# A change to a kernel

A Trainium2 kernel in raw Bass. Each change is traced through the code before it is run; then its result is given, and at the end why.

## The inputs

From the reference program:

~~~python
kernel_name = 'mk_lm_tower_d1_tok_ids2048_r4_72dcc9'
~~~

The reference program's inputs, by name, type and shape:

~~~text
x: int32 [32, 256]
L0_tok_weight: float32 [32000, 512]
L0_tok_extra: float32 [4, 512]
L0_attn_W_act: float32 [512, 1024]
L0_attn_W_val: float32 [512, 512]
L0_attn_W_rec: float32 [512, 1024]
L0_ffn_weight: float32 [512, 512]
L0_ffn_rram_variation: float32 [512, 512]
~~~

## The kernel

This version passes the check below. Parts that the changes do not touch are left out, as marked.

~~~python
from contextlib import ExitStack
import numpy as np
import concourse.bass as bass
from concourse import mybir
ALU = mybir.AluOpType
ACT = mybir.ActivationFunctionType
AX = mybir.AxisListType
F32 = mybir.dt.float32
F16 = mybir.dt.float16
I32 = mybir.dt.int32
P = 128
BATCH, SEQ, DIM, VOCAB, EXTRA = 32, 256, 512, 32000, 4
TOKENS = BATCH * SEQ
BLOCK = 512
NBLK = TOKENS // BLOCK
NSEQ = BLOCK // SEQ
TT = BLOCK // P
KT = DIM // P
PAIRS = KT // 2
SLOTS = 5
EPS = 1e-5
X_SCALE = 256.0
KV_SCALE = 2.0 ** 14
W_EXP = 12
EXP_MASK = 0x7F800000
TWO_PI = float(np.float32(2 * np.pi))
HALF_PI = float(np.float32(np.pi / 2))
PI_IN = 3.1415925
X_THRESHOLD, W_THRESHOLD, W_LEVEL = 0.33, 0.2, 0.6
D1, E, D3 = range(3)
ODD_FIRST = (1, 0, 3, 2)
def phase_steps():
    steps, total = np.zeros(SEQ, np.float32), 0.0
    for t in range(SEQ):
        want = ((t + 1) % 8) * np.pi / 4
        if want > np.pi:
            want -= 2 * np.pi
        steps[t] = np.float32(want - total)
        total += float(steps[t])
    return steps
def tower_kernel(nc, ids, table, w_act, w_val, w_rec, w_ffn, w_var, steps, out):
    with ExitStack() as ctx:
        def sb(name, shape, dt=F32):
            return ctx.enter_context(nc.sbuf_tensor(name, shape, dt))
        def sem(name):
            return ctx.enter_context(nc.semaphore(name))
        bank = [ctx.enter_context(nc.psum_tensor(f"bank{b}", [P, 512], F32)) for b in range(8)]
        step_row = sb("step_row", [P, SEQ])
        half = sb("half", [P, 2, TT])
        half_pi = sb("half_pi", [P, 1])
        rows = sb("rows", [P, TOKENS // P], I32)
        ones = sb("ones", [P, P])
        wact = [sb(f"wact_{n}", [P, 3, KT, DIM], F16) for n in ("hi", "lo")]
        wrec = [sb(f"wrec_{n}", [P, 3, KT, DIM], F16) for n in ("hi", "lo")]
        wval = [sb(f"wval_{n}", [P, KT, DIM], F16) for n in ("hi", "lo")]
        wffn = [sb(f"wffn_{n}", [P, KT, DIM], F16) for n in ("hi", "lo")]
        h = sb("h", [P, SLOTS, TT, DIM])
        xo = sb("xo", [P, NSEQ, DIM])
        xe = sb("xe", [P, NSEQ, DIM])
        xs = sb("xs", [P, NSEQ, DIM])
        x16 = [sb(f"x16_{n}", [P, 3, NSEQ, DIM], F16) for n in ("hi", "lo")]
        xT = [[sb(f"xT_{n}{b}", [P, 3, NSEQ, KT, P], F16) for n in ("hi", "lo")] for b in range(2)]
        chain = sb("chain", [P, 3, PAIRS, 2, BLOCK])
        z, ab, cd = [chain[:, n, :, :, :] for n in range(3)]
        kv = [sb(f"kv_{n}", [P, PAIRS, 2, BLOCK], F16) for n in ("hi", "lo")]
        r4 = sb("r4", [P, TT, DIM])
# ... lines 67 to 77 left out
        act_nat = chain[:, 0:2, :, :, :].rearrange("p n r c t -> p (n r c t)")
        act_sum = cd.rearrange("p r c t -> p (r c t)")
# ... lines 80 to 84 left out
        sign = wffn[1][:, :, :].rearrange("p k c -> p (k c)")
        def two_tap(nat):
            return nat.rearrange("p (k j c) -> p k j c", k=KT, j=2)
        d3_first = r4[:, 0:NSEQ, :]
        def by_k(flat):
            return flat.rearrange("p (k c) -> p k c", k=KT)
        ACT_W, REC_W, VAL_W, FFN_W = range(4)
        chunk_max = sb("chunk_max", [P, 2, KT])
        amax = sb("amax", [P, 4])
        amax_pos = sb("amax_pos", [P, 4])
        pow2 = sb("pow2", [P, 4])
        wscale = sb("wscale", [P, 4])
        unscale = sb("unscale", [P, 4])
        UNSCALE = [2.0 ** -W_EXP / X_SCALE] * 2 + [2.0 ** -W_EXP / KV_SCALE, 2.0 ** -W_EXP * 0.5]
        s_ids, s_ones, s_steps, s_woken = sem("s_ids"), sem("s_ones"), sem("s_steps"), sem("s_pow_woken")
        s_halfpi = sem("s_half_pi")
        s_const, s_zero, s_marked = sem("s_constants"), sem("s_shift_zeroed"), sem("s_banks_marked")
        s_wact = [sem(f"s_wact_loaded{k}") for k in range(KT)]
        s_wrec = [sem(f"s_wrec_loaded{k}") for k in range(KT)]
# ... lines 104 to 107 left out
        s_sc = [sem(f"s_scale_steps{w}") for w in range(4)]
        s_wsum, s_tap = [sem("s_act_sum"), sem("s_rec_sum")], sem("s_act_sum_pool")
        s_ve_even, s_rstd_even, s_nb_even = sem("s_ve_even"), sem("s_rstd_even"), sem("s_nbias_even")
        s_whi = [sem(f"s_w_hi{w}") for w in range(4)]
# ... lines 112 to 119 left out
        s_xo, s_xe, s_shift = sem("s_odd_rows"), sem("s_even_rows"), sem("s_shifted")
        s_d3, s_d1 = sem("s_d3"), sem("s_d1")
        s_hi = [sem(f"s_x_hi{n}") for n in range(3)]
        s_lo = [sem(f"s_x_lo{n}") for n in range(3)]
        s_xT = [[sem(f"s_xT{n}{a}") for a in range(2)] for n in range(3)]
# ... lines 125 to 141 left out
        LAST = NBLK - 1
        def has(j):
            return 0 <= j < NBLK
        @block.sync
        def _(sp):
            def load(nat, w, k, done):
                sp.dma_start(two_tap(nat)[:, k, :, :],
                             w.rearrange("(j k p) c -> k p j c", j=2, p=P)[k, :, :, :]).then_inc(done, 16)
            def shift(j):
                sp.wait_ge(s_xo, 2 * j + 2)
                if j > 0:
                    sp.wait_ge(s_d1, j)
                else:
                    sp.wait_ge(s_zero, 1)
                    sp.wait_ge(s_marked, 2)
                sp.dma_start(xs[1:113, :, :], xo[0:112, :, :]).then_inc(s_shift, 16)
                sp.dma_start(xs[113:128, :, :], xo[112:127, :, :]).then_inc(s_shift, 16)
            def x_transpose(j, kind, a):
                sp.wait_ge((s_hi, s_lo)[a][kind], j + 1)
                if j >= 2:
                    sp.wait_ge(s_rps, 4 * (j - 2) + 4)
                sp.dma_start_transpose(
                    xT[j % 2][a][:, kind, :, :, :].rearrange("p s k t -> p (s k) t"),
                    x16[a][:, kind, :, :].rearrange("p s c -> p (s c)")).then_inc(s_xT[kind][a], 16)
            def x_transposes(j):
                for kind in (E, D3, D1):
                    for a in range(2):
                        x_transpose(j, kind, a)
            def q_transpose(j, t):
                sp.wait_ge(s_q, 4 * j + t + 1)
                if j > 0:
                    sp.wait_ge(s_fps, 4 * (j - 1) + t + 1)
                sp.dma_start_transpose(qT[:, t, :, :], q[:, t, :]).then_inc(s_qT[t], 16)
            def store(j):
                sp.wait_ge(s_fin, 4 * j + 4)
                sp.dma_start(out_v[j, :, :, :],
                             h[:, j % SLOTS, :, :].rearrange("p (s e) d -> p s (e d)", e=2))\
                    .then_inc(s_out, 16)
            sp.dma_start(rows[:, :], ids[:, :]).then_inc(s_ids, 16)
            for k in range(KT):
                load(act_nat, w_act, k, s_wact[k])
            sp.dma_start(step_row[:, :], steps[:, :]).then_inc(s_steps, 16)
            x_transpose(0, E, 0)
            x_transpose(0, E, 1)
            shift(0)
            x_transpose(0, D3, 0)
            x_transpose(0, D3, 1)
            x_transpose(0, D1, 0)
            x_transpose(0, D1, 1)
            sp.dma_start(by_k(val_nat), w_val.rearrange("(k p) c -> p k c", p=P)).then_inc(s_wval, 16)
            for i in range(NBLK):
                if has(i + 1):
# ... lines 194 to 214 left out
        def _(pool):
            def gather(j):
                for t in (0, 2, 1, 3) if j == 0 else range(TT):
                    pool.indirect_dma_start(
                        h[:, j % SLOTS, t, :], None, table,
                        bass.IndirectOffsetOnAxis(ap=rows[:, TT * j + t:TT * j + t + 1], axis=0),
                    ).then_inc(s_first[t] if j == 0 else s_gath[j % SLOTS], 16)
            def inverse_std(j):
                pool.wait_ge(s_ve[0], j + 1)
                pool.wait_ge(s_xo, 2 * j)
                pool.wait_ge(s_xe, 2 * j)
                pool.tensor_tensor(rstd[:, :], ve[0][:, :], half[:, 0, :], ALU.pow).then_inc(s_rstd, 1)
            def plain_std(j):
                pool.wait_ge(s_ve[1], j + 1)
                pool.tensor_tensor(std[:, :], ve[1][:, :], half[:, 1, :], ALU.pow).then_inc(s_std, 1)
            pool.memset(xs[:, :, :], 0.0).then_inc(s_zero, 1)
            pool.memset(half[:, 0, :], -0.5).then_inc(s_const, 1)
            pool.memset(half[:, 1, :], 0.5).then_inc(s_const, 1)
            pool.wait_ge(s_const, 2)
            pool.tensor_tensor(std[:, :], half[:, 1, :], half[:, 1, :], ALU.pow).then_inc(s_woken, 1)
            pool.wait_ge(s_ids, 16)
            gather(0)
# ... lines 237 to 240 left out
            pool.wait_ge(s_ve_even, 1)
            pool.tensor_tensor(rstd[:, 0:TT:2], ve[0][:, 0:TT:2], half[:, 0, 0:TT:2], ALU.pow).then_inc(s_rstd_even, 1)
            pool.wait_ge(s_ve[0], 1)
            pool.tensor_tensor(rstd[:, 1:TT:2], ve[0][:, 1:TT:2], half[:, 0, 1:TT:2], ALU.pow).then_inc(s_rstd, 1)
            gather(1)
            for k in range(KT):
                pool.wait_ge(s_wrec[k], 16)
            pool.wait_ge(s_lo[D1], 1)
            pool.tensor_tensor(by_k(rec_sum), two_tap(rec_nat)[:, :, 0, :], two_tap(rec_nat)[:, :, 1, :],
                               ALU.add).then_inc(s_wsum[1], 1)
            inverse_std(1)
            for i in range(NBLK):
                if i == 0:
                    pool.wait_ge(s_wlo[REC_W], 3)
                    for a in range(2):
                        pool.wait_ge(s_xT[D1][a], 32)
                    pool.dma_start(by_k(ffn_nat), w_ffn.rearrange("(k p) c -> p k c", p=P)).then_inc(s_wffn, 16)
                    gather(2)
                    pool.wait_ge(s_wlo[VAL_W], 1)
                    pool.dma_start(by_k(var_nat), w_var.rearrange("(k p) c -> p k c", p=P)).then_inc(s_wvar, 16)
                    gather(3)
                if i == 2:
# ... lines 263 to 276 left out
        def _(pe):
            PARTS = ((0, 0), (0, 1), (1, 0))
            MOVING_LO_LAST = ((0, 0), (1, 0), (0, 1))
            WEIGHT_LO_FIRST_BLOCK = ((0, 0), (0, 1), (1, 0))
            FINISH = (WEIGHT_LO_FIRST_BLOCK[-1], MOVING_LO_LAST[-1])
            WEIGHT_LO_LAST = ((0, 0), (0, 1), (1, 0))
            def act_part(i, p, kind, e, a, b, two):
                c = 2 * p + two
                dst = bank[4 + 2 * p + e][:, two * SEQ:(two + 1) * SEQ]
                for k in range(KT):
                    ins = pe.matmul(dst.rearrange("p (s t) -> p s t", s=NSEQ),
                                    wact[a][:, kind, k, c * P:(c + 1) * P],
                                    xT[i % 2][b][:, kind, :, k, :],
                                    start=(kind == E and two == 0 and a == 0 and b == 0 and k == 0),
                                    stop=(kind != E and two == 1 and (a, b) == FINISH[i > 0] and k == KT - 1),
                                    skip_group_check=True)
                return ins
            def act_term(i, p, kind, e):
                for two in range(2):
                    for a, b in MOVING_LO_LAST:
                        if two == 0 and p == 0 and a == 0:
                            pe.wait_ge(s_xT[kind][b], 16 * (i + 1))
                        ins = act_part(i, p, kind, e, a, b, two)
                return ins
            def first_act_term(kind, e, n_hi, n_lo, done):
                for a, b in WEIGHT_LO_FIRST_BLOCK:
                    if a == 0:
                        pe.wait_ge(s_xT[kind][b], 16)
                        pe.wait_ge(s_whi[ACT_W], n_hi)
                    else:
                        pe.wait_ge(s_wlo[ACT_W], n_lo)
                    for p in range(PAIRS):
                        if kind == D3 and a == 0 and b == 0:
                            pe.wait_ge(s_acopy, p + 1)
                        act_part(0, p, kind, e, a, b, 0)
                        ins = act_part(0, p, kind, e, a, b, 1)
                        if a == 1:
                            ins.then_inc(done, 1)
            def bound(w):
                pe.wait_ge(s_amax[w], 1)
                pe.matmul(bank[w % 3][:, 0:1], ones[:, :], amax[:, w:w + 1], start=True, stop=True)\
                    .then_inc(s_bound[w], 1)
            def act_shared(i):
                for p in range(PAIRS):
                    pe.wait_ge(s_rsig, 4 * (i - 1) + 2 * p + 2)
                    act_term(i, p, E, 0).then_inc(s_ashare, 1)
            def act_rest(i, p):
                pe.wait_ge(s_acopy, 2 * i + p + 1)
                act_term(i, p, D3, 1).then_inc(s_aps, 1)
                if i == 2 and p == 1:
                    pe.wait_ge(s_t, 1)
                    bound(FFN_W)
                act_term(i, p, D1, 0).then_inc(s_aps, 1)
# ... lines 330 to 340 left out
            def rec_product(i):
                for s in range(NSEQ):
                    pe.wait_ge(s_z, 4 * i + 2 * s + 2)
                    rec_term(i, s, E, 0, 1).then_inc(s_rshare, 1)
                for s in range(NSEQ):
                    pe.wait_ge(s_rcopy, 2 * i + s + 1)
                    rec_term(i, s, D3, 1, 2).then_inc(s_rps, 1)
                    rec_term(i, s, D1, 0, 3).then_inc(s_rps, 1)
# ... lines 349 to 362 left out
            def ffn_product(j, t):
# ... lines 364 to 368 left out
                for k in range(KT):
                    for b in (0, 1):
                        ins = pe.matmul(bank[t + 4 * (j == LAST)][:, :], qT[:, t, k, :], wffn[b][:, k, :],
                                        start=(n == 0), stop=(n == 2 * KT - 1))
                        n += 1
                ins.then_inc(s_fps, 1)
            pe.wait_ge(s_zero, 1)
            for b in (5, 7):
                pe.matmul(bank[b][:, :], xs[:, 0, 0:P // 2].bitcast(F16), xs[:, 1, 0:DIM // 2].bitcast(F16),
                          start=True, stop=True).then_inc(s_marked, 1)
            pe.wait_ge(s_ones, 1)
            bound(ACT_W)
            first_act_term(E, 0, 2, 2, s_ashare)
            first_act_term(D3, 1, 4, 3, s_aps_odd)
            bound(REC_W)
            first_act_term(D1, 0, 5, 4, s_aps_even)
# ... lines 385 to 414 left out
        def _(act):
            def load(nat, w, k, done):
                act.dma_start(two_tap(nat)[:, k, :, :],
                              w.rearrange("(j k p) c -> k p j c", j=2, p=P)[k, :, :, :]).then_inc(done, 16)
            def weight_hi(w, dst, src):
                act.activation(dst, src, ACT.Identity, scale=wscale[:, w:w + 1]).then_inc(s_whi[w], 1)
            def norm(j, t, dst, done):
                act.activation(dst, h[:, j % SLOTS, t, :], ACT.Identity,
                               bias=nbias[:, t:t + 1], scale=rstd[:, t:t + 1]).then_inc(done, 1)
            def norm_odd(j):
                act.wait_ge(s_nb, j + 1)
                if j > 0:
                    act.wait_ge(s_lo[D3], j)
                for s in range(NSEQ):
                    norm(j, 2 * s + 1, xo[:, s, :], s_xo)
            def norm_even(j):
                if j > 0:
                    act.wait_ge(s_lo[D1], j)
                for s in range(NSEQ):
                    norm(j, 2 * s, xe[:, s, :], s_xe)
            def x_hi(j, kind):
                src, ready, count = {E: (xe, s_xe, 2 * j + 2), D3: (xo, s_d3, j + 1), D1: (xe, s_d1, j + 1)}[kind]
                if j == 0 and kind == D3:
                    src = d3_first
                act.wait_ge(ready, count)
                if j > 0:
                    act.wait_ge(s_xT[kind][0], 16 * j)
                act.activation(x16[0][:, kind, :, :], src[:, :, :], ACT.Copy).then_inc(s_hi[kind], 1)
            def act_copy(i, p):
                act.wait_ge(s_ashare, 2 * i + p + 1)
                if i == 0:
                    act.wait_ge(s_marked, p + 1)
                act.activation(bank[5 + 2 * p][:, :], bank[4 + 2 * p][:, :], ACT.Copy).then_inc(s_acopy, 1)
            def rec_copy(i, s):
                act.wait_ge(s_rshare, 2 * i + s + 1)
                act.activation(bank[5 + 2 * s][:, :], bank[4 + 2 * s][:, :], ACT.Copy).then_inc(s_rcopy, 1)
            def z_sigmoid(i, n):
                p, e = n // 2, 1 - n % 2
# ... lines 453 to 461 left out
            def squares(j):
                flat = r4[:, :, :]
                act.wait_ge(s_rsig, 4 * j + 4)
                act.activation(flat, flat, ACT.Square).then_inc(s_r2, 1)
                act.wait_ge(s_r2, j + 1)
                act.activation(flat, flat, ACT.Square).then_inc(s_r4, 1)
            def kv_hi(j):
                act.wait_ge(s_parts, 2 * j + 2)
                if j > 0:
                    act.wait_ge(s_vps, 4 * j)
                act.activation(kv[0].rearrange("p r c (m e q) -> p (r c m) e q", m=NSEQ, e=2),
                               z.rearrange("p r c (m q e) -> p (r c m) e q", m=NSEQ, e=2),
                               ACT.Copy).then_inc(s_kvhi, 2)
            def pair_kv_hi(j, r):
                act.wait_ge(s_parts, 2 * j + r + 1)
                if r == 0 and j > 0:
                    act.wait_ge(s_vps, 4 * j)
                act.activation(kv[0][:, r, :, :].rearrange("p c (m e q) -> p (c m) e q", m=NSEQ, e=2),
                               z[:, r, :, :].rearrange("p c (m q e) -> p (c m) e q", m=NSEQ, e=2),
                               ACT.Copy).then_inc(s_kvhi, 1)
            def last_squares(half):
                flat = r4[:, 2 * half:2 * half + 2, :]
                act.wait_ge(s_rsig, 4 * LAST + 2 * half + 2)
                act.activation(flat, flat, ACT.Square).then_inc(s_r2, 1)
                act.wait_ge(s_r2, LAST + half + 1)
                act.activation(flat, flat, ACT.Square).then_inc(s_r4, 1)
            def modulus_exp(i):
                act.wait_ge(s_mod, 4 * i + 4)
                act.activation(ab[:, :, 1, :], ab[:, :, 1, :], ACT.Exp, scale=0.5).then_inc(s_exp, 1)
            def z_square(i):
                act.wait_ge(s_zc, 2 * i + 2)
                act.activation(ab, z, ACT.Square).then_inc(s_sq, 1)
            def logarithms(i):
                act.preload_act_table_set("natural_log_exp_and_others")
                act.activation(cd, z, ACT.Ln).then_inc(s_lnz, 1)
                act.wait_ge(s_sum, i + 1)
                act.activation(ab[:, :, 0, :], ab[:, :, 0, :], ACT.Ln).then_inc(s_lns, 1)
            def tangent(i):
                act.wait_ge(s_diff, i + 1)
                act.activation(cd[:, :, 0, :], cd[:, :, 0, :], ACT.Tanh, scale=0.5).then_inc(s_tanh, 1)
            def arctangent(i):
                act.wait_ge(s_tanh, i + 1)
                act.activation(cd[:, :, 0, :], cd[:, :, 0, :], ACT.Arctan).then_inc(s_atan, 1)
            def sines(i):
                act.preload_act_table_set("trig_and_small")
                act.wait_ge(s_rest, i + 1)
                act.activation(cd[:, :, 1, :], cd[:, :, 0, :], ACT.Abs).then_inc(s_abs, 2)
                act.wait_ge(s_ang, i + 1)
                act.activation(z[:, :, 1, :], z[:, :, 1, :], ACT.Sin).then_inc(s_sin, 2)
                act.wait_ge(s_abs, 2 * i + 2)
                act.activation(z[:, :, 0, :], cd[:, :, 1, :], ACT.Sin, bias=half_pi[:, :], scale=-1.0)\
                    .then_inc(s_sin, 2)
                act.preload_act_table_set("sigmoid_and_others")
# ... lines 515 to 525 left out
            def rec_sigmoid(i, n):
                t = ODD_FIRST[n]
                if i > 0:
                    act.wait_ge(s_h1, 4 * (i - 1) + t + 1)
                act.wait_ge(s_rps, 4 * i + n + 1)
                act.activation(r4[:, t, :], bank[4 + t][:, :], ACT.Sigmoid,
                               scale=unscale[:, REC_W:REC_W + 1]).then_inc(s_rsig, 1)
            def half_k(ap, n):
                return ap[:, 2 * n:2 * n + 2, :]
            act.preload_act_table_set("sigmoid_and_others")
# ... lines 536 to 538 left out
            act.wait_ge(s_halfpi, 1)
            act.wait_ge(s_nb_even, 1)
            norm_even(0)
            x_hi(0, E)
            act.wait_ge(s_sc[ACT_W], 4)
            act.wait_ge(s_wsum[0], 1)
            act.wait_ge(s_tap, KT - 1)
            for n in range(2):
                weight_hi(ACT_W, half_k(wact[0][:, E, :, :], n), half_k(by_k(act_sum), n))
            norm_odd(0)
            weight_hi(ACT_W, half_k(wact[0][:, D3, :, :], 0), half_k(two_tap(act_nat)[:, :, 1, :], 0))
            x_hi(0, D3)
            weight_hi(ACT_W, half_k(wact[0][:, D3, :, :], 1), half_k(two_tap(act_nat)[:, :, 1, :], 1))
            x_hi(0, D1)
            act_copy(0, 0)
            act_copy(0, 1)
            weight_hi(ACT_W, wact[0][:, D1, :, :], two_tap(act_nat)[:, :, 0, :])
            act.wait_ge(s_sc[REC_W], 4)
            act.wait_ge(s_wsum[1], 1)
            weight_hi(REC_W, wrec[0][:, E, :, :], by_k(rec_sum))
            act.wait_ge(s_wlo[ACT_W], 4)
            z_sigmoid(0, 0)
            z_sigmoid(0, 1)
# ... lines 562 to 711 left out
        def _(dve):
            def scans(dst, done, data0, data1, initial, op0, op1):
                for p in range(PAIRS):
                    for s in range(NSEQ):
                        cols = slice(s * SEQ, (s + 1) * SEQ)
                        dve.tensor_tensor_scan(dst[:, p, 1, cols], data0[:, p, 0, cols],
                                               step_row[:, :] if data1 is None else data1[:, p, cols],
                                               initial, op0, op1).then_inc(done, 1)
            def largest(dst, src, done):
                dve.tensor_reduce(dst, src, AX.XY if len(src.shape) == 3 else AX.X, ALU.max,
                                  apply_absolute_value=True).then_inc(done, 1)
            def weight_scale(w):
                one = slice(w, w + 1)
                dve.wait_ge(s_bound[w], 1)
                dve.tensor_scalar(amax_pos[:, one], bank[w % 3][:, 0:1], 1e-30, None, ALU.max).then_inc(s_sc[w], 1)
                dve.wait_ge(s_sc[w], 1)
                dve.tensor_scalar(pow2[:, one].bitcast(I32), amax_pos[:, one].bitcast(I32), EXP_MASK, None,
                                  ALU.bitwise_and).then_inc(s_sc[w], 1)
                dve.wait_ge(s_sc[w], 2)
                dve.tensor_scalar(wscale[:, one].bitcast(I32), pow2[:, one].bitcast(I32), -1.0,
                                  float((2 * 127 + W_EXP) << 23), ALU.mult, ALU.add).then_inc(s_sc[w], 1)
                dve.tensor_scalar(unscale[:, one], pow2[:, one], UNSCALE[w], None, ALU.mult).then_inc(s_sc[w], 1)
            def weight_lo(w, n, lo, src, hi):
                dve.wait_ge(s_sc[w], 4)
                dve.wait_ge(s_whi[w], n + 1)
                dve.scalar_tensor_tensor(lo, src, wscale[:, w:w + 1], hi, ALU.mult, ALU.subtract)\
                    .then_inc(s_wlo[w], 1)
            def two_tap_lo(w, n, dst, nat, total):
                kind = (E, D3, D1)[n]
                src = {E: by_k(total), D3: two_tap(nat)[:, :, 1, :], D1: two_tap(nat)[:, :, 0, :]}[kind]
                weight_lo(w, n, dst[1][:, kind, :, :], src, dst[0][:, kind, :, :])
            def rec_chunk(k):
                dve.wait_ge(s_wrec[k], 16)
                largest(chunk_max[:, 1, k:k + 1], two_tap(rec_nat)[:, k, :, :], s_chunk[1])
            def norm_stats(j):
                dve.wait_ge(s_gath[j % SLOTS], 64 * (j // SLOTS + (j % SLOTS > 0)))
                for t in range(TT):
                    dve.bn_stats(stats[0][:, t, :], h[:, j % SLOTS, t, :]).then_inc(s_bn[0], 1)
                for t in range(TT):
                    dve.wait_ge(s_bn[0], 4 * j + t + 1)
                    dve.bn_aggr(mv[0][:, t, :], stats[0][:, t, :]).then_inc(s_mv[0], 1)
                dve.wait_ge(s_mv[0], 4 * j + 4)
                dve.tensor_scalar(ve[0][:, :], mv[0][:, :, 1], EPS, X_SCALE ** -2, ALU.add, ALU.mult)\
                    .then_inc(s_ve[0], 1)
            def norm_bias(j):
                dve.wait_ge(s_rstd, j + 1)
                if j > 0:
                    dve.wait_ge(s_xe, 2 * j)
                dve.scalar_tensor_tensor(nbias[:, :], mv[0][:, :, 0], -1.0, rstd[:, :], ALU.mult, ALU.mult)\
                    .then_inc(s_nb, 1)
            def x_lo(j, kind):
                src = (xo if j > 0 else d3_first) if kind == D3 else xe
                if kind == E:
                    dve.wait_ge(s_xe, 2 * j + 2)
                elif kind == D3:
                    dve.wait_ge(s_d3, j + 1)
                else:
                    dve.wait_ge(s_d1, j + 1)
                dve.wait_ge(s_hi[kind], j + 1)
                if j > 0:
                    dve.wait_ge(s_xT[kind][1], 16 * j)
                dve.tensor_tensor(x16[1][:, kind, :, :], src[:, :, :], x16[0][:, kind, :, :], ALU.subtract)\
                    .then_inc(s_lo[kind], 1)
            def odd_difference(j):
                dve.wait_ge(s_shift, 32 * (j + 1))
                dve.wait_ge(s_xe, 2 * j + 2)
                dve.tensor_tensor(xo[:, :, :], xo[:, :, :], xe[:, :, :], ALU.subtract).then_inc(s_d3, 1)
            def first_odd_difference():
                dve.wait_ge(s_xo, 2)
                dve.wait_ge(s_xe, 2)
                dve.tensor_tensor(d3_first, xo[:, :, :], xe[:, :, :], ALU.subtract).then_inc(s_d3, 1)
            def even_difference(j):
                dve.wait_ge(s_hi[E], j + 1)
                dve.wait_ge(s_shift, 32 * (j + 1))
                dve.tensor_tensor(xe[:, :, :], xs[:, :, :], xe[:, :, :], ALU.subtract).then_inc(s_d1, 1)
            def clamp_z(i, p):
                dve.wait_ge(s_z, 4 * i + 2 * p + 2)
                dve.tensor_scalar(z[:, p, :, :], z[:, p, :, :], 0.5, None, ALU.max).then_inc(s_zc, 1)
            def square_sum(i):
                dve.wait_ge(s_sq, i + 1)
                dve.tensor_tensor(ab[:, :, 0, :], ab[:, :, 0, :], ab[:, :, 1, :], ALU.add).then_inc(s_sum, 1)
            def log_ratio(i):
                dve.wait_ge(s_lnz, i + 1)
                dve.tensor_tensor(cd[:, :, 0, :], cd[:, :, 1, :], cd[:, :, 0, :], ALU.subtract).then_inc(s_diff, 1)
            def largest_scan(i):
                dve.wait_ge(s_lns, i + 1)
                scans(ab, s_max, ab, ab[:, :, 0, :], -1e30, ALU.max, ALU.max)
            def modulus_scan(i):
                dve.wait_ge(s_max, 4 * i + 4)
                scans(ab, s_mod, ab, ab[:, :, 1, :], 0.0, ALU.add, ALU.subtract)
            def turns(i):
                dve.wait_ge(s_atan, i + 1)
                scans(cd, s_turn, cd, None, 0.0, ALU.add, ALU.add)
            def reduce_angle(i):
                rest, total = cd[:, :, 0, :], cd[:, :, 1, :]
                whole = rest.bitcast(I32)
                dve.wait_ge(s_turn, 4 * i + 4)
                dve.tensor_scalar(whole, total, 1 / TWO_PI, None, ALU.mult).then_inc(s_whole, 1)
                dve.wait_ge(s_whole, i + 1)
                dve.scalar_tensor_tensor(rest, whole, -TWO_PI, total, ALU.mult, ALU.add).then_inc(s_rest, 1)
                dve.wait_ge(s_rest, i + 1)
                dve.tensor_scalar(z[:, :, 1, :], rest, PI_IN, -PI_IN, ALU.min, ALU.max).then_inc(s_ang, 1)
            def parts(i):
                dve.wait_ge(s_exp, i + 1)
                for p in range(PAIRS):
                    dve.wait_ge(s_sin, 4 * i + 2 * p + 2 if i == 0 else 4 * i + 4)
                    dve.scalar_tensor_tensor(z[:, p, :, :],
                                             ab[:, p, 1, :].unsqueeze(1).broadcast_to([P, 2, BLOCK]),
                                             KV_SCALE, z[:, p, :, :], ALU.mult, ALU.mult).then_inc(s_parts, 1)
            def kv_lo(j):
                dve.wait_ge(s_kvhi, 2 * j + 2)
                dve.tensor_tensor(kv[1].rearrange("p r c (m e q) -> p (r c m) e q", m=NSEQ, e=2),
                                  z.rearrange("p r c (m q e) -> p (r c m) e q", m=NSEQ, e=2),
                                  kv[0].rearrange("p r c (m e q) -> p (r c m) e q", m=NSEQ, e=2),
                                  ALU.subtract).then_inc(s_kvlo, 2)
            def pair_kv_lo(j, r):
                dve.wait_ge(s_kvhi, 2 * j + r + 1)
                dve.tensor_tensor(kv[1][:, r, :, :].rearrange("p c (m e q) -> p (c m) e q", m=NSEQ, e=2),
                                  z[:, r, :, :].rearrange("p c (m q e) -> p (c m) e q", m=NSEQ, e=2),
                                  kv[0][:, r, :, :].rearrange("p c (m e q) -> p (c m) e q", m=NSEQ, e=2),
                                  ALU.subtract).then_inc(s_kvlo, 1)
            def gate(j, t):
                dve.wait_ge(s_r4, j + 1 + (j == LAST and t >= 2))
                dve.wait_ge(s_vps, 4 * j + t + 1)
                dve.scalar_tensor_tensor(r4[:, t, :], r4[:, t, :], 0.0625, bank[t + 4 * (j == LAST)][:, :],
                                         ALU.max, ALU.mult)\
                    .then_inc(s_t, 1)
            def residual(j, t):
                rows_t = h[:, j % SLOTS, t, :]
                dve.wait_ge(s_t, 4 * j + t + 1)
                dve.scalar_tensor_tensor(rows_t, r4[:, t, :], unscale[:, VAL_W:VAL_W + 1], rows_t,
                                         ALU.mult, ALU.add).then_inc(s_h1, 1)
            def gates(j, pair):
                for t in (2 * pair, 2 * pair + 1):
                    gate(j, t)
                for t in (2 * pair, 2 * pair + 1):
                    residual(j, t)
            def h1_stats(j, t):
                dve.wait_ge(s_h1, 4 * j + t + 1)
                dve.bn_stats(stats[1][:, t, :], h[:, j % SLOTS, t, :]).then_inc(s_bn[1], 1)
            def h1_var(j):
                for t in range(TT):
                    dve.wait_ge(s_bn[1], 4 * j + t + 1)
                    dve.bn_aggr(mv[1][:, t, :], stats[1][:, t, :]).then_inc(s_mv[1], 1)
                dve.wait_ge(s_mv[1], 4 * j + 4)
                dve.tensor_scalar(ve[1][:, :], mv[1][:, :, 1], EPS, None, ALU.add).then_inc(s_ve[1], 1)
            def thresholds(j):
                dve.wait_ge(s_std, j + 1)
                dve.scalar_tensor_tensor(thr_lo[:, :], std[:, :], -X_THRESHOLD, mv[1][:, :, 0], ALU.mult, ALU.add)\
                    .then_inc(s_thr, 1)
                dve.scalar_tensor_tensor(thr_hi[:, :], std[:, :], X_THRESHOLD, mv[1][:, :, 0], ALU.mult, ALU.add)\
                    .then_inc(s_thr, 1)
            def below(j, t, ready):
                dve.wait_ge(s_thr, ready)
                if j > 0:
                    dve.wait_ge(s_qT[t], 16 * j)
                dve.tensor_scalar(q[:, t, :], h[:, j % SLOTS, t, :], thr_lo[:, t:t + 1], None, ALU.is_lt)\
                    .then_inc(s_below, 1)
            def ternary(j, t):
                dve.wait_ge(s_below, 4 * j + t + 1)
                dve.scalar_tensor_tensor(q[:, t, :], h[:, j % SLOTS, t, :], thr_hi[:, t:t + 1], q[:, t, :],
                                         ALU.is_gt, ALU.subtract).then_inc(s_q, 1)
            def ternaries(j):
                for t in range(TT):
                    below(j, t, 2 * j + 2)
                for t in range(TT):
                    ternary(j, t)
            def final(j, t):
                rows_t = h[:, j % SLOTS, t, :]
                dve.wait_ge(s_fps, 4 * j + t + 1)
                dve.scalar_tensor_tensor(rows_t, bank[t + 4 * (j == LAST)][:, :], unscale[:, FFN_W:FFN_W + 1], rows_t,
                                         ALU.mult, ALU.add).then_inc(s_fin, 1)
            dve.memset(half_pi[:, :], HALF_PI).then_inc(s_halfpi, 1)
            dve.memset(ones[:, :], 1.0).then_inc(s_ones, 1)
            def act_chunk(k):
                dve.wait_ge(s_wact[k], 16)
                largest(chunk_max[:, 0, k:k + 1], two_tap(act_nat)[:, k, :, :], s_chunk[0])
            def act_lo_half(n):
                k = slice(2 * n, 2 * n + 2)
                weight_lo(ACT_W, n, wact[1][:, E, k, :], by_k(act_sum)[:, k, :], wact[0][:, E, k, :])
            def first_stats(e, done):
                tiles = slice(e, TT, 2)
                for s in range(NSEQ):
                    dve.wait_ge(s_first[2 * s + e], 16)
                    dve.bn_stats(stats[0][:, 2 * s + e, :], h[:, 0, 2 * s + e, :]).then_inc(s_bn[0], 1)
                for s in range(NSEQ):
                    dve.wait_ge(s_bn[0], 2 * e + s + 1)
                    dve.bn_aggr(mv[0][:, 2 * s + e, :], stats[0][:, 2 * s + e, :]).then_inc(s_mv[0], 1)
                dve.wait_ge(s_mv[0], 2 * e + 2)
                dve.tensor_scalar(ve[0][:, tiles], mv[0][:, tiles, 1], EPS, X_SCALE ** -2, ALU.add, ALU.mult)\
                    .then_inc(done, 1)
            def first_bias(e, ready, done):
                tiles = slice(e, TT, 2)
                dve.wait_ge(ready, 1)
                dve.scalar_tensor_tensor(nbias[:, tiles], mv[0][:, tiles, 0], -1.0, rstd[:, tiles],
                                         ALU.mult, ALU.mult).then_inc(done, 1)
# ... lines 908 to 915 left out
            dve.tensor_tensor(by_k(act_sum)[:, KT - 1, :], two_tap(act_nat)[:, KT - 1, 0, :],
                              two_tap(act_nat)[:, KT - 1, 1, :], ALU.add).then_inc(s_wsum[0], 1)
            weight_scale(ACT_W)
            first_stats(1, s_ve[0])
            first_bias(1, s_rstd, s_nb)
            x_lo(0, E)
            act_lo_half(0)
            act_lo_half(1)
            first_odd_difference()
            rec_chunk(0)
            x_lo(0, D3)
            rec_chunk(1)
            even_difference(0)
            weight_lo(ACT_W, 3, wact[1][:, D3, :, :], two_tap(act_nat)[:, :, 1, :], wact[0][:, D3, :, :])
            x_lo(0, D1)
            rec_chunk(2)
            rec_chunk(3)
            dve.wait_ge(s_chunk[1], KT)
            largest(amax[:, REC_W:REC_W + 1], chunk_max[:, 1, :], s_amax[REC_W])
            weight_scale(REC_W)
# ... lines 936 to 1118 left out
def kernel(x, L0_tok_weight, L0_tok_extra, L0_attn_W_act, L0_attn_W_val, L0_attn_W_rec, L0_ffn_weight,
# ... lines 1120 to 1122 left out
    def by_c_tile(w, axis):
        w = np.moveaxis(np.asarray(w), axis, 0)
        w = w.reshape(PAIRS, P, 2, -1).transpose(0, 2, 1, 3).reshape(DIM, -1)
        return np.moveaxis(w, 0, axis)
# ... lines 1127 to 1137 left out
    args = [nc.dram_tensor(name, a.shape, mybir.dt.from_np(a.dtype), kind="ExternalInput").ap()
            for name, a in arrays.items()]
    out = nc.dram_tensor("out", (BATCH, SEQ, DIM), F32, kind="ExternalOutput").ap()
# ... lines 1141 to 1144 left out
~~~

## The check

Each version is built for the chip and then run in the instruction-level simulator with its race detector on. The run must end, and the outputs must be finite and agree with the reference within bounds. A version can fail by a data race, a semaphore race, a deadlock, NaN or inf, wrong values, a read of memory that it has not written, or a refusal by the build. The simulator fills memory that was never written with NaN and refuses most reads of bytes that still belong to an earlier tile.

## Change 1, to the kernel above

~~~diff
--- before.py
+++ after.py
@@ -50,6 +50,7 @@
         half_pi = sb("half_pi", [P, 1])
         rows = sb("rows", [P, TOKENS // P], I32)
         ones = sb("ones", [P, P])
+        ident = sb("ident", [P, P])
         wact = [sb(f"wact_{n}", [P, 3, KT, DIM], F16) for n in ("hi", "lo")]
         wrec = [sb(f"wrec_{n}", [P, 3, KT, DIM], F16) for n in ("hi", "lo")]
         wval = [sb(f"wval_{n}", [P, KT, DIM], F16) for n in ("hi", "lo")]
@@ -85,10 +86,15 @@
         sign = wffn[1][:, :, :].rearrange("p k c -> p (k c)")
         def two_tap(nat):
             return nat.rearrange("p (k j c) -> p k j c", k=KT, j=2)
-        d3_first = r4[:, 0:NSEQ, :]
+        even_T = kv[0][:, :, :, :].rearrange("p r c t -> p (r c t)").bitcast(F32)
+        def first_T(s):
+            return even_T[:, s * DIM:(s + 1) * DIM]
+        def tokens_last(flat):
+            return flat.rearrange("p (k t) -> p k t", k=KT)
         def by_k(flat):
             return flat.rearrange("p (k c) -> p k c", k=KT)
         ACT_W, REC_W, VAL_W, FFN_W = range(4)
+        BOUND_BANK = (2, 1, 2, 0)
         chunk_max = sb("chunk_max", [P, 2, KT])
         amax = sb("amax", [P, 4])
         amax_pos = sb("amax_pos", [P, 4])
@@ -97,6 +103,10 @@
         unscale = sb("unscale", [P, 4])
         UNSCALE = [2.0 ** -W_EXP / X_SCALE] * 2 + [2.0 ** -W_EXP / KV_SCALE, 2.0 ** -W_EXP * 0.5]
         s_ids, s_ones, s_steps, s_woken = sem("s_ids"), sem("s_ones"), sem("s_steps"), sem("s_pow_woken")
+        s_ident, s_Teven, s_Todd, s_evenT = sem("s_ident"), sem("s_even_turned"), sem("s_odd_turned"), sem("s_even_kept")
+        s_fd3, s_fd1 = sem("s_first_d3"), sem("s_first_d1")
+        s_fhi = [sem(f"s_first_hi{n}") for n in range(3)]
+        s_flo = [sem(f"s_first_lo{n}") for n in range(3)]
         s_halfpi = sem("s_half_pi")
         s_const, s_zero, s_marked = sem("s_constants"), sem("s_shift_zeroed"), sem("s_banks_marked")
         s_wact = [sem(f"s_wact_loaded{k}") for k in range(KT)]
@@ -149,15 +159,15 @@
                              w.rearrange("(j k p) c -> k p j c", j=2, p=P)[k, :, :, :]).then_inc(done, 16)
             def shift(j):
                 sp.wait_ge(s_xo, 2 * j + 2)
-                if j > 0:
-                    sp.wait_ge(s_d1, j)
+                if j > 1:
+                    sp.wait_ge(s_d1, j - 1)
                 else:
                     sp.wait_ge(s_zero, 1)
                     sp.wait_ge(s_marked, 2)
                 sp.dma_start(xs[1:113, :, :], xo[0:112, :, :]).then_inc(s_shift, 16)
                 sp.dma_start(xs[113:128, :, :], xo[112:127, :, :]).then_inc(s_shift, 16)
             def x_transpose(j, kind, a):
-                sp.wait_ge((s_hi, s_lo)[a][kind], j + 1)
+                sp.wait_ge((s_hi, s_lo)[a][kind], j)
                 if j >= 2:
                     sp.wait_ge(s_rps, 4 * (j - 2) + 4)
                 sp.dma_start_transpose(
@@ -180,14 +190,8 @@
             sp.dma_start(rows[:, :], ids[:, :]).then_inc(s_ids, 16)
             for k in range(KT):
                 load(act_nat, w_act, k, s_wact[k])
+            sp.wait_ge(s_flo[D1], NSEQ)
             sp.dma_start(step_row[:, :], steps[:, :]).then_inc(s_steps, 16)
-            x_transpose(0, E, 0)
-            x_transpose(0, E, 1)
-            shift(0)
-            x_transpose(0, D3, 0)
-            x_transpose(0, D3, 1)
-            x_transpose(0, D1, 0)
-            x_transpose(0, D1, 1)
             sp.dma_start(by_k(val_nat), w_val.rearrange("(k p) c -> p k c", p=P)).then_inc(s_wval, 16)
             for i in range(NBLK):
                 if has(i + 1):
@@ -227,7 +231,9 @@
             def plain_std(j):
                 pool.wait_ge(s_ve[1], j + 1)
                 pool.tensor_tensor(std[:, :], ve[1][:, :], half[:, 1, :], ALU.pow).then_inc(s_std, 1)
-            pool.memset(xs[:, :, :], 0.0).then_inc(s_zero, 1)
+            pool.wait_ge(s_ones, 1)
+            pool.affine_select(ident[:, :], ones[:, :], pattern=[[-1, P]], compare_op=ALU.is_equal, fill=0.0,
+                               base=0, channel_multiplier=1).then_inc(s_ident, 1)
             pool.memset(half[:, 0, :], -0.5).then_inc(s_const, 1)
             pool.memset(half[:, 1, :], 0.5).then_inc(s_const, 1)
             pool.wait_ge(s_const, 2)
@@ -245,7 +251,7 @@
             gather(1)
             for k in range(KT):
                 pool.wait_ge(s_wrec[k], 16)
-            pool.wait_ge(s_lo[D1], 1)
+            pool.wait_ge(s_flo[D1], NSEQ)
             pool.tensor_tensor(by_k(rec_sum), two_tap(rec_nat)[:, :, 0, :], two_tap(rec_nat)[:, :, 1, :],
                                ALU.add).then_inc(s_wsum[1], 1)
             inverse_std(1)
@@ -253,7 +259,7 @@
                 if i == 0:
                     pool.wait_ge(s_wlo[REC_W], 3)
                     for a in range(2):
-                        pool.wait_ge(s_xT[D1][a], 32)
+                        pool.wait_ge(s_xT[D1][a], 16)
                     pool.dma_start(by_k(ffn_nat), w_ffn.rearrange("(k p) c -> p k c", p=P)).then_inc(s_wffn, 16)
                     gather(2)
                     pool.wait_ge(s_wlo[VAL_W], 1)
@@ -280,10 +286,10 @@
             WEIGHT_LO_FIRST_BLOCK = ((0, 0), (0, 1), (1, 0))
             FINISH = (WEIGHT_LO_FIRST_BLOCK[-1], MOVING_LO_LAST[-1])
             WEIGHT_LO_LAST = ((0, 0), (0, 1), (1, 0))
-            def act_part(i, p, kind, e, a, b, two):
+            def act_part(i, p, kind, e, a, b, two, ks=range(KT)):
                 c = 2 * p + two
                 dst = bank[4 + 2 * p + e][:, two * SEQ:(two + 1) * SEQ]
-                for k in range(KT):
+                for k in ks:
                     ins = pe.matmul(dst.rearrange("p (s t) -> p s t", s=NSEQ),
                                     wact[a][:, kind, k, c * P:(c + 1) * P],
                                     xT[i % 2][b][:, kind, :, k, :],
@@ -295,13 +301,25 @@
                 for two in range(2):
                     for a, b in MOVING_LO_LAST:
                         if two == 0 and p == 0 and a == 0:
-                            pe.wait_ge(s_xT[kind][b], 16 * (i + 1))
+                            pe.wait_ge(s_xT[kind][b], 16 * i)
                         ins = act_part(i, p, kind, e, a, b, two)
                 return ins
+            def turn(src, s, dst, done):
+                for k in range(KT):
+                    ins = pe.matmul(dst[:, k * P:(k + 1) * P], src[:, s, k * P:(k + 1) * P], ident[:, :],
+                                    start=True, stop=True, is_transpose=True)
+                ins.then_inc(done, 1)
+            def first_even_high():
+                pe.wait_ge(s_fhi[E], NSEQ)
+                for half in range(2):
+                    pe.wait_ge(s_whi[ACT_W], half + 1)
+                    for p in range(PAIRS):
+                        for two in range(2):
+                            act_part(0, p, E, 0, 0, 0, two, (2 * half, 2 * half + 1))
             def first_act_term(kind, e, n_hi, n_lo, done):
-                for a, b in WEIGHT_LO_FIRST_BLOCK:
+                for a, b in WEIGHT_LO_FIRST_BLOCK[kind == E:]:
                     if a == 0:
-                        pe.wait_ge(s_xT[kind][b], 16)
+                        pe.wait_ge((s_fhi, s_flo)[b][kind], NSEQ)
                         pe.wait_ge(s_whi[ACT_W], n_hi)
                     else:
                         pe.wait_ge(s_wlo[ACT_W], n_lo)
@@ -314,7 +332,7 @@
                             ins.then_inc(done, 1)
             def bound(w):
                 pe.wait_ge(s_amax[w], 1)
-                pe.matmul(bank[w % 3][:, 0:1], ones[:, :], amax[:, w:w + 1], start=True, stop=True)\
+                pe.matmul(bank[BOUND_BANK[w]][:, 0:1], ones[:, :], amax[:, w:w + 1], start=True, stop=True)\
                     .then_inc(s_bound[w], 1)
             def act_shared(i):
                 for p in range(PAIRS):
@@ -378,6 +396,15 @@
                           start=True, stop=True).then_inc(s_marked, 1)
             pe.wait_ge(s_ones, 1)
             bound(ACT_W)
+            pe.wait_ge(s_ident, 1)
+            for s in range(NSEQ):
+                pe.wait_ge(s_xe, s + 1)
+                turn(xe, s, bank[s], s_Teven)
+            first_even_high()
+            pe.wait_ge(s_sc[ACT_W], 1)
+            for s in range(NSEQ):
+                pe.wait_ge(s_xo, s + 1)
+                turn(xo, s, bank[2 + s], s_Todd)
             first_act_term(E, 0, 2, 2, s_ashare)
             first_act_term(D3, 1, 4, 3, s_aps_odd)
             bound(REC_W)
@@ -423,23 +450,34 @@
                                bias=nbias[:, t:t + 1], scale=rstd[:, t:t + 1]).then_inc(done, 1)
             def norm_odd(j):
                 act.wait_ge(s_nb, j + 1)
-                if j > 0:
-                    act.wait_ge(s_lo[D3], j)
+                if j == 1:
+                    act.wait_ge(s_Todd, NSEQ)
+                if j > 1:
+                    act.wait_ge(s_lo[D3], j - 1)
                 for s in range(NSEQ):
                     norm(j, 2 * s + 1, xo[:, s, :], s_xo)
             def norm_even(j):
-                if j > 0:
-                    act.wait_ge(s_lo[D1], j)
+                if j == 1:
+                    act.wait_ge(s_Teven, NSEQ)
+                if j > 1:
+                    act.wait_ge(s_lo[D1], j - 1)
                 for s in range(NSEQ):
                     norm(j, 2 * s, xe[:, s, :], s_xe)
             def x_hi(j, kind):
-                src, ready, count = {E: (xe, s_xe, 2 * j + 2), D3: (xo, s_d3, j + 1), D1: (xe, s_d1, j + 1)}[kind]
-                if j == 0 and kind == D3:
-                    src = d3_first
+                src, ready, count = {E: (xe, s_xe, 2 * j + 2), D3: (xo, s_d3, j), D1: (xe, s_d1, j)}[kind]
                 act.wait_ge(ready, count)
-                if j > 0:
-                    act.wait_ge(s_xT[kind][0], 16 * j)
+                if j > 1:
+                    act.wait_ge(s_xT[kind][0], 16 * (j - 1))
                 act.activation(x16[0][:, kind, :, :], src[:, :, :], ACT.Copy).then_inc(s_hi[kind], 1)
+            def first_hi(kind, s):
+                src, ready = {E: (bank[s], s_Teven), D3: (r4[:, s, :], s_fd3), D1: (r4[:, 2 + s, :], s_fd1)}[kind]
+                act.wait_ge(ready, s + 1)
+                if kind == D1:
+                    act.wait_ge(s_fd1, NSEQ + 1)
+                act.activation(xT[0][0][:, kind, s, :, :], tokens_last(src[:, :]), ACT.Copy).then_inc(s_fhi[kind], 1)
+            def keep_even(s):
+                act.wait_ge(s_flo[E], s + 1)
+                act.activation(first_T(s), bank[s][:, :], ACT.Copy).then_inc(s_evenT, 1)
             def act_copy(i, p):
                 act.wait_ge(s_ashare, 2 * i + p + 1)
                 if i == 0:
@@ -539,19 +577,24 @@
             act.wait_ge(s_halfpi, 1)
             act.wait_ge(s_nb_even, 1)
             norm_even(0)
-            x_hi(0, E)
             act.wait_ge(s_sc[ACT_W], 4)
             act.wait_ge(s_wsum[0], 1)
             act.wait_ge(s_tap, KT - 1)
+            weight_hi(ACT_W, half_k(wact[0][:, E, :, :], 0), half_k(by_k(act_sum), 0))
+            for s in range(NSEQ):
+                first_hi(E, s)
+            weight_hi(ACT_W, half_k(wact[0][:, E, :, :], 1), half_k(by_k(act_sum), 1))
+            norm_odd(0)
+            for s in range(NSEQ):
+                keep_even(s)
             for n in range(2):
-                weight_hi(ACT_W, half_k(wact[0][:, E, :, :], n), half_k(by_k(act_sum), n))
-            norm_odd(0)
-            weight_hi(ACT_W, half_k(wact[0][:, D3, :, :], 0), half_k(two_tap(act_nat)[:, :, 1, :], 0))
-            x_hi(0, D3)
-            weight_hi(ACT_W, half_k(wact[0][:, D3, :, :], 1), half_k(two_tap(act_nat)[:, :, 1, :], 1))
-            x_hi(0, D1)
+                weight_hi(ACT_W, half_k(wact[0][:, D3, :, :], n), half_k(two_tap(act_nat)[:, :, 1, :], n))
+            for s in range(NSEQ):
+                first_hi(D3, s)
             act_copy(0, 0)
             act_copy(0, 1)
+            for s in range(NSEQ):
+                first_hi(D1, s)
             weight_hi(ACT_W, wact[0][:, D1, :, :], two_tap(act_nat)[:, :, 0, :])
             act.wait_ge(s_sc[REC_W], 4)
             act.wait_ge(s_wsum[1], 1)
@@ -723,7 +766,7 @@
             def weight_scale(w):
                 one = slice(w, w + 1)
                 dve.wait_ge(s_bound[w], 1)
-                dve.tensor_scalar(amax_pos[:, one], bank[w % 3][:, 0:1], 1e-30, None, ALU.max).then_inc(s_sc[w], 1)
+                dve.tensor_scalar(amax_pos[:, one], bank[BOUND_BANK[w]][:, 0:1], 1e-30, None, ALU.max).then_inc(s_sc[w], 1)
                 dve.wait_ge(s_sc[w], 1)
                 dve.tensor_scalar(pow2[:, one].bitcast(I32), amax_pos[:, one].bitcast(I32), EXP_MASK, None,
                                   ALU.bitwise_and).then_inc(s_sc[w], 1)
@@ -760,29 +803,45 @@
                 dve.scalar_tensor_tensor(nbias[:, :], mv[0][:, :, 0], -1.0, rstd[:, :], ALU.mult, ALU.mult)\
                     .then_inc(s_nb, 1)
             def x_lo(j, kind):
-                src = (xo if j > 0 else d3_first) if kind == D3 else xe
+                src = xo if kind == D3 else xe
                 if kind == E:
                     dve.wait_ge(s_xe, 2 * j + 2)
                 elif kind == D3:
-                    dve.wait_ge(s_d3, j + 1)
+                    dve.wait_ge(s_d3, j)
                 else:
-                    dve.wait_ge(s_d1, j + 1)
-                dve.wait_ge(s_hi[kind], j + 1)
-                if j > 0:
-                    dve.wait_ge(s_xT[kind][1], 16 * j)
+                    dve.wait_ge(s_d1, j)
+                dve.wait_ge(s_hi[kind], j)
+                if j > 1:
+                    dve.wait_ge(s_xT[kind][1], 16 * (j - 1))
                 dve.tensor_tensor(x16[1][:, kind, :, :], src[:, :, :], x16[0][:, kind, :, :], ALU.subtract)\
                     .then_inc(s_lo[kind], 1)
             def odd_difference(j):
-                dve.wait_ge(s_shift, 32 * (j + 1))
+                dve.wait_ge(s_shift, 32 * j)
                 dve.wait_ge(s_xe, 2 * j + 2)
                 dve.tensor_tensor(xo[:, :, :], xo[:, :, :], xe[:, :, :], ALU.subtract).then_inc(s_d3, 1)
-            def first_odd_difference():
-                dve.wait_ge(s_xo, 2)
-                dve.wait_ge(s_xe, 2)
-                dve.tensor_tensor(d3_first, xo[:, :, :], xe[:, :, :], ALU.subtract).then_inc(s_d3, 1)
+            def first_lo(kind, s):
+                src = {E: bank[s], D3: r4[:, s, :], D1: r4[:, 2 + s, :]}[kind]
+                dve.wait_ge(s_fhi[kind], s + 1)
+                if kind == D3:
+                    dve.wait_ge(s_fd3, s + 1)
+                if kind == D1:
+                    dve.wait_ge(s_fd1, NSEQ + 1)
+                dve.tensor_tensor(xT[0][1][:, kind, s, :, :], tokens_last(src[:, :]), xT[0][0][:, kind, s, :, :],
+                                  ALU.subtract).then_inc(s_flo[kind], 1)
+            def first_odd_difference(s):
+                dve.wait_ge(s_Todd, s + 1)
+                dve.wait_ge(s_evenT, s + 1)
+                dve.tensor_tensor(r4[:, s, :], bank[2 + s][:, :], first_T(s), ALU.subtract).then_inc(s_fd3, 1)
+            def first_even_difference(s):
+                dve.tensor_tensor(tokens_last(r4[:, 2 + s, :])[:, :, 1:P], tokens_last(bank[2 + s][:, :])[:, :, 0:P - 1],
+                                  tokens_last(first_T(s))[:, :, 1:P], ALU.subtract).then_inc(s_fd1, 1)
+            def first_even_edge():
+                dve.tensor_scalar(r4[:, 2:4, :].rearrange("p s (k t) -> p (s k) t", k=KT)[:, :, 0:1],
+                                  even_T.rearrange("p (g t) -> p g t", g=NSEQ * KT)[:, :, 0:1], -1.0, None,
+                                  ALU.mult).then_inc(s_fd1, 1)
             def even_difference(j):
-                dve.wait_ge(s_hi[E], j + 1)
-                dve.wait_ge(s_shift, 32 * (j + 1))
+                dve.wait_ge(s_hi[E], j)
+                dve.wait_ge(s_shift, 32 * j)
                 dve.tensor_tensor(xe[:, :, :], xs[:, :, :], xe[:, :, :], ALU.subtract).then_inc(s_d1, 1)
             def clamp_z(i, p):
                 dve.wait_ge(s_z, 4 * i + 2 * p + 2)
@@ -883,6 +942,7 @@
                                          ALU.mult, ALU.add).then_inc(s_fin, 1)
             dve.memset(half_pi[:, :], HALF_PI).then_inc(s_halfpi, 1)
             dve.memset(ones[:, :], 1.0).then_inc(s_ones, 1)
+            dve.memset(xs[:, :, :], 0.0).then_inc(s_zero, 1)
             def act_chunk(k):
                 dve.wait_ge(s_wact[k], 16)
                 largest(chunk_max[:, 0, k:k + 1], two_tap(act_nat)[:, k, :, :], s_chunk[0])
@@ -918,18 +978,22 @@
             weight_scale(ACT_W)
             first_stats(1, s_ve[0])
             first_bias(1, s_rstd, s_nb)
-            x_lo(0, E)
+            for s in range(NSEQ):
+                first_lo(E, s)
             act_lo_half(0)
             act_lo_half(1)
-            first_odd_difference()
-            rec_chunk(0)
-            x_lo(0, D3)
-            rec_chunk(1)
-            even_difference(0)
+            for s in range(NSEQ):
+                first_odd_difference(s)
+            for s in range(NSEQ):
+                first_even_difference(s)
+            first_even_edge()
+            for s in range(NSEQ):
+                first_lo(D3, s)
             weight_lo(ACT_W, 3, wact[1][:, D3, :, :], two_tap(act_nat)[:, :, 1, :], wact[0][:, D3, :, :])
-            x_lo(0, D1)
-            rec_chunk(2)
-            rec_chunk(3)
+            for s in range(NSEQ):
+                first_lo(D1, s)
+            for k in range(KT):
+                rec_chunk(k)
             dve.wait_ge(s_chunk[1], KT)
             largest(amax[:, REC_W:REC_W + 1], chunk_max[:, 1, :], s_amax[REC_W])
             weight_scale(REC_W)
~~~

### Trace

1. Hunks in order.
- Tensors: `ident` is added (512 B per partition). `d3_first` goes; `even_T` views kv[0] as F32. `BOUND_BANK = (2,1,2,0)` is new, and 12 semaphores are added.
- SP: `shift` and `x_transpose` counts drop by one block. Block 0's transposes and shift go, and a wait on `s_flo[D1]` is added.
- Pool: the `xs` memset becomes `affine_select` into `ident`; the rec_sum wait becomes `s_flo[D1]`, and the `s_xT[D1]` wait goes from 32 to 16.
- PE: `act_part` gets `ks`; `turn` and `first_even_high` are new (banks 0-3, 4, 6). First-term waits use `s_fhi`/`s_flo`.
- ACT: `first_hi` and `keep_even` are new; norm waits are shifted, and the start order changes.
- DVE: `first_lo`, `first_even_difference`, `first_even_edge` are new, and `first_odd_difference` is rewritten; `xs` is zeroed here; the rec chunks move later.

2. Space. kv[0] is 2·2·512·2 = 4096 B, or 1024 F32, which equals `NSEQ*DIM`. Printed large tensors come to 198436 B before `ident`. With `ident` that is 198948 B. q and qT and small buffers are declared in omitted lines, so the full total cannot be formed; growth is 512 B.

3. Is `ident` an identity? The affine value is p - i. Where it is zero `ones` is kept, elsewhere 0.0. Pool waits `s_ones` 1, and both operands are SBUF. PE waits `s_ident` 1 before `turn`.

4. Is `turn` legal and oriented correctly? The stationary operand is `src[:, s, k*P:(k+1)*P]` and the moving one is `ident`, F32 into an F32 bank. By the Trainium skill on TensorE, out = in.T @ identity. The output has channel on partitions and token on columns k·128+t, which is the layout (s, k, t) of xT. Each transpose has start=True in the same bank. That clears bits, not data, and nothing accumulates there. The increment sits on the last matmul, and the skill says matmuls complete in order.

5. Banks 0-3. `bound(ACT_W)` writes bank 2, and `weight_scale` reads bank 2 and raises `s_sc[ACT_W]` to 1. PE waits for that 1 before turning xo into banks 2 and 3. The even turns use banks 0 and 1. Is a bank touched by two engines at once?
- Bank 0: PE raises `s_Teven` to 1, ACT `first_hi(E,0)` reads, `s_fhi[E]` 1 lets DVE `first_lo(E,0)` read, and `s_flo[E]` 1 lets `keep_even(0)` read. Strictly chained. Bank 1 is the same with count 2.
- Banks 2, 3: only DVE reads, after `s_Todd` 1 and 2.
- `bound(REC_W)` writes bank 1 after `s_amax[REC_W]`, raised by DVE after `s_evenT` 2. Closed.
- VAL_W and FFN_W keep banks 2 and 0, as 2%3 and 3%3 gave.

6. Accumulation. `first_even_high` runs k=0,1 for all (p,two), then k=2,3. `start` is true only for two=0, k=0: once in bank 4, once in bank 6. The two=1 columns find cleared bits and overwrite. `first_act_term(E)` uses `WEIGHT_LO_FIRST_BLOCK[1:]`, so (0,0) is not added twice. D3 uses the full tuple since `kind == E` is 0. D1 finds bits set in banks 4 and 6.

7. Values. D3 is `bank[2+s] - first_T(s)`, which is odd minus even. D1 for t=1..127 is odd[t-1] minus even[t], and the edge gives -even[0]. The old path had xs row 0 zero and the same difference. Is r4's edge column read too soon? Both `first_hi(D1)` and `first_lo(D1)` wait `s_fd1` 3, counted 1, 2 from the differences and 3 from the edge. All increments are DVE's, and the waits before `first_hi(D1,0)` are met in order. The even differences have no wait of their own, but `first_odd_difference(1)` has already waited `s_Todd` 2 and `s_evenT` 2 on that queue.

8. Can the start deadlock?
- ACT: norm_even, whi 1, first_hi(E) (needs Teven), whi 2, norm_odd (needs `s_nb` 1), keep_even (needs flo[E]), whi 3, 4, first_hi(D3) (needs fd3), act_copy (needs ashare), first_hi(D1).
- DVE: scale, first_bias, first_lo(E), wlo 1, 2, fd3, fd1, first_lo(D3), wlo 3 (needs whi 4), first_lo(D1), rec chunks.
- PE: bound, even turns, first_even_high (fhi[E] 2, whi 1, 2), odd turns (`s_xo`), E rest (flo[E] 2, wlo 2), D3 (fhi[D3] 2, whi 4, acopy 1, 2).

`s_ashare` needs only flo[E] and wlo 2, both before any ACT copy. `first_lo(D1)` on DVE needs ACT's `first_hi(D1)`, after those copies. PE's D3 (1,0) wants wlo 3, which DVE raises before that. No cycle.

9. r4 reuse. Old `d3_first` covered slots 0 and 1; now slots 2 and 3 are written as well. rec_sum and val_nat are defined in omitted lines. If either is in r4, Pool and SP both wait `s_flo[D1]` 2, after DVE's last read and, through `s_fhi[D1]`, ACT's. rec_nat needs 16 KiB in one view, which r4 at 8 KiB cannot hold. act_nat and act_sum are chain. No overlap shows in printed lines.

10. kv[0]. The last read is DVE's edge. `pair_kv_hi(0, r)` waits `s_parts`, raised by DVE later, and ACT already waited `s_fd1` 3. Closed. The first write of even_T, by `keep_even`, precedes its reads through `s_evenT`.

11. Shifted counts. Block 1: `x_hi` waits `s_d3`/`s_d1` 1 and raises `s_hi` to 1. `x_transpose(1)` waits 1, and `act_term(1)` waits 16. Block 2: `x_hi` waits `s_xT` 16, and `norm_odd` waits `s_lo[D3]` 1. Block 15: `x_transpose` waits 15, `odd_difference` waits `s_shift` 480 after 15 pairs of DMAs, and `act_term` waits 240. Pool's 16 on `s_xT[D1]` is still block 1's transpose, the event 32 used to name. `shift(1)` uses the else branch (`s_zero`, `s_marked` 2), and `shift(2)` waits `s_d1` 1. All agree.

12. Overwrites of xo and xe for block 1. Their only block 0 readers are the turns. `norm_odd(1)` waits `s_Todd` 2 and `norm_even(1)` waits `s_Teven` 2. xT[0] is next written by `x_transpose(2)` after `s_rps` 4, behind block 0's products. `shift(1)` writes xs after `s_marked` 2, the PE read.

13. xs zeroing. DVE raises `s_zero`; PE's marking matmuls wait for it and SP's shift does too. Row 0 stays zero, since the shift writes rows 1..127. rec_term and other omitted lines could hold waits on renumbered semaphores. They are not shown and nothing is inferred from them.

14. Forecast. The riskiest new access is the reuse of bank 2, from the scale bound to the odd turn, closed by `pe.wait_ge(s_sc[ACT_W], 1)`. Next is kv[0] as scratch, closed by `s_evenT` and `s_parts`. No printed line yields a fault, so a pass is expected; what remains is aliasing and waits in omitted lines.

Verdict before the run: it passes the check (chance of passing: 85 in 100).

### Result

The version passed the check. It also gave the right result on a Trainium2 chip.

## Why change 1 passed

A near version failed with a data race:

~~~text
PsumBankConflict: PSUM bank conflict (core 0): Activation READ(bank0) and the earlier DVE READ(bank0) both use PSUM bank 0, partitions 0-31, and nothing orders them: the earlier instruction is DVE instruction #26 and engine Activation is only synchronized with DVE instructions through #25.
Prior Instruction I-7422 : DVE TensorTensor wait:S[s_first_hi1]>=1 out=[dt.float16@xT_lo0_set+1024:[[3072, 128], [1, 512]]] in=[dt.float32@bank0_set:[[512, 128], [1, 512]], dt.float16@xT_hi0_set+1024:[[3072, 128], [1, 512]]] op=AluOpType.subtract  update:S[s_first_lo1]++1
[cut]
~~~

From that version to this one:

~~~diff
--- before.py
+++ after.py
@@ -477,4 +477,5 @@
                 act.activation(xT[0][0][:, kind, s, :, :], tokens_last(src[:, :]), ACT.Copy).then_inc(s_fhi[kind], 1)
             def keep_even(s):
+                act.wait_ge(s_flo[E], s + 1)
                 act.activation(first_T(s), bank[s][:, :], ACT.Copy).then_inc(s_evenT, 1)
             def act_copy(i, p):
~~~

The easiest place to break is banks 0 and 1, where one PE result has two readers on different engines. After `turn` fills `bank[s]`, ACT reads it in `first_hi(E, s)`, DVE reads it in `first_lo(E, s)`, and ACT reads it again in `keep_even(s)`. `dve.wait_ge(s_fhi[kind], s + 1)` orders DVE behind ACT's first read. `act.wait_ge(s_flo[E], s + 1)` orders ACT's second read behind DVE's.

The near version lacks only that second wait. Its message names an Activation read of bank 0 and the earlier DVE subtract that waits `s_first_hi1` and increments `s_first_lo1`, which is `first_lo(E, 0)`. ACT was synchronized with DVE only through #25, while the subtract is #26. #25 is likely `first_bias`, whose `s_nb` increment `norm_odd(0)` waits on just before `keep_even`.

The deciding rule comes from the message and from the Trainium skill's page on PSUM, which agree. Two engines on one bank and quadrant must be ordered even when both only read, and the page reports ScalarE-read against VectorE-read raising the collision error on trn2. The near version on a chip: not run.

The trace in hindsight. The forecast was right, and step 5 decided it by chaining `s_Teven`, `s_fhi[E]` and `s_flo[E]` over bank 0 and giving bank 1 the same with count 2.

Step 8 has a false claim: "`s_ashare` needs only flo[E] and wlo 2". `first_act_term(E, 0, 2, 2, s_ashare)` also waits `s_whi[ACT_W]` 2, and its PE queue first passes `s_fhi[E]` 2 and `s_xo` 1 and 2. ACT raises all of these before its copies, so the no-cycle result stands.

Step 14 ranks bank 2 first; the near run shows the bank 0 order was a live risk. The pass settles the doubts left open in steps 2, 9 and 13, which rested on omitted lines: space, aliasing of r4, and renumbered waits.

To carry over. When a change makes both ACT and DVE read a PE result straight from one PSUM bank, list every read of that bank in turn and find the wait that orders each pair across engines, read against read included.
